# A change to a kernel

A Trainium2 kernel in raw Bass. Each change is traced through the code before it is run; then its result is given, and at the end why.

## The inputs

From the reference program:

~~~python
kernel_name = 'mk_flamingo_gated_d1_seqx_r4_ee61b5'
~~~

The reference program's inputs, by name, type and shape:

~~~text
x: float32 [4, 512, 256]
ctx_1024: float32 [4, 512, 256]
g_xattn: float32 [1]
g_ffn: float32 [1]
L0_xattn_W_proj: float32 [256, 256]
L0_xattn_b_proj: float32 [256]
L0_ffn_Wg: float32 [8, 256]
L0_ffn_W1: float32 [8, 512, 256]
L0_ffn_W2: float32 [8, 512, 256]
L0_ffn_W3: float32 [8, 256, 512]
~~~

## The kernel

This version passes the check below. Parts that the changes do not touch are left out, as marked.

~~~python
from contextlib import ExitStack
import numpy as np
import concourse.bass as bass
from concourse import mybir
F32 = mybir.dt.float32
BF16 = mybir.dt.bfloat16
F16 = mybir.dt.float16
U32 = mybir.dt.uint32
I32 = mybir.dt.int32
ALU = mybir.AluOpType
ACT = mybir.ActivationFunctionType
AX = mybir.AxisListType
P = 128
B, T, D = 4, 512, 256
H, HD, WINDOW = 16, 16, 64
E, FI, TOPK = 8, 512, 2
NTOK = B * T
TPB = T // P
NT = NTOK // P
DB, FB = D // P, FI // P
EPS = 1e-5
Q_SCALE = 1.0 / HD ** 0.5
QUAD = 32
BAND = QUAD + 2 * WINDOW
PARTS = 6 * HD
ROWS = PARTS + 3
GROUP = 4
NG = H // GROUP
SLOTS_OF = (((0, 1, 2), (3, 5), (4,)), ((2, 3, 4), (1, 5), (0,)))
NEG = -1e30
REGION = NTOK + P
NTILES = NTOK * TOPK // P + E - 1
SPARE = E - 1
DROWS = SPARE + 1
ROW = D + 2
CHUNK = DB * FI
NCHUNKS = 3 * E
X_SCALE = 2.0 ** 11
SPLIT_ORDER = [chunk for i in range(E) for chunk in ((0, i), (1 + i // (E // 2), i % (E // 2)))]
SPLIT_ORDER += [(w, e) for w in (1, 2) for e in range(E // 2, E)]
STAGED = [i for i, (w, _) in enumerate(SPLIT_ORDER) if w]
PLACES = 6
def stage_of(i):
    n = STAGED.index(i)
    return n % PLACES, n // PLACES + 1, STAGED[n - PLACES] if n >= PLACES else None
C_ID, C_MS, C_MT = 0, P, P + 3 * BAND
C_UP = C_MT + 2 * P
C_ONE = C_UP + P
NCB = C_ONE + P
F_ID, F_ONE = 0, P
C_IOTA, C_REG = 2 * P, 2 * P + E
C_TILE = C_REG + E
C_DEST = C_TILE + NTILES
C_HALF = C_DEST + NT
C_P = C_HALF + NTILES
NCF = C_P + 1
SHEADS = [(0, 3), (3, 3), (6, 2)]
NS = DB * len(SHEADS)
def max_unit(i):
    half, i = divmod(i, NS * TPB // 2)
    k, n = SHEADS[i % len(SHEADS)]
    return i // len(SHEADS), range(DB * k + half, DB * (k + n) + half - 1, DB)
P_BUFS = 3
def constants():
# ... lines 65 to 67 left out
    for kind in range(3):
# ... lines 69 to 95 left out
    pad[:, :, D] = (NTOK + spare[:, None] * P + p[None, :]).astype(np.int32).view(np.float32)
    return c, np.ascontiguousarray(cb), pad
SCAN_UNIT = ((8, 9, 10, 11, 12, 13, 14, 15), (2, 4, 12, 13, 14, 15), (2, 4, 6, 7, 9, 10, 11, 12, 13, 14))
SCANS = [(b, v) for b, units in enumerate(SCAN_UNIT) for v in units]
PREPARE = ({1: ["kpart1", "ln1"], 2: ["xn"], 3: ["ksplit", "qturn"], 6: ["qpart1"], 7: ["qsplit"], 8: ["xbias"], 9: ["even"]},
           {6: ["ln1"], 7: ["xn"], 8: ["kpart1", "qturn"], 9: ["ksplit", "qpart1"], 10: ["qsplit"], 11: ["even"],
            12: ["xbias"]})
def heads_of(g):
    first = DB * GROUP * (g % 2) + g // 2
    return range(first, first + DB * GROUP - 1, DB)
def prepare(b, names):
    made = {"even": ("stack", b, 0), "kpart1": ("part1", b, 0), "ksplit": ("split", b, 0), "qpart1": ("part1", b, 1), "qsplit": ("split", b, 1)}
    return [made.get(name, (name, b)) for name in names]
def schedule():
    steps = [("ln1", 0), ("xn", 0), ("qturn", 0), ("part1", 0, 0), ("split", 0, 0), ("part1", 0, 1), ("split", 0, 1),
             ("stack", 0, 0), ("part1", 1, 0), ("split", 1, 0), ("vcopy", 0)]
    smax = [("smax", 0, u) for u in range(NS * TPB)]
    steps += smax[0:10] + [("ln1", 1)] + smax[10:]
    steps += [("mrow", 0), ("mturn", 0), ("xn", 1), ("qturn", 1), ("part1", 1, 1), ("split", 1, 1), ("stack", 1, 0),
              ("stack", 1, 1), ("bias",)]
    second = {4: [("vcopy", 1), ("xbias", 0)], 6: [("xbias", 1)]}
    splits = 0
    for b in range(B):
        first, last = (5, 13) if b == 0 else (0, 12)
        taken = 0
        for v in range(4 * NG):
            due = taken
            if b + 1 < B and first <= v:
                due = min(NS * TPB, -(-NS * TPB * (v + 1 - first) // (last - first)))
            banks = [("smax", b + 1, u) for u in range(taken, due)]
            taken = due
            steps.append(("score", b, v, 0))
            if b == B - 1 and splits:
                steps.append(("wlow", splits - 1))
            steps += banks[0:1]
# ... lines 131 to 151 left out
            if b < B - 1:
                steps += [("wscan", i) for i in range(NCHUNKS) if SCANS[i] == (b, v)]
                again = [i for i in range(NCHUNKS) if SCANS[i] == (b, v) or b == 1 and v == 0 and SCANS[i][0] == 0]
                steps += [("wload", i + E) for i in again if i + E < NCHUNKS and (b or not again)]
                if b == B - 2:
                    steps += {15: [("wpower",)]}.get(v, [])
            else:
                steps += {0: [("wturn",)], 1: [("wcast",)]}.get(v, [])
                if v >= 2:
                    steps.append(("whigh", splits))
                    splits += 1
            if b == B - 2 and v == 8:
                steps.append(("wstage",))
            if b + 2 < B:
                steps += prepare(b + 2, PREPARE[b].get(v, []))
            if b == 0:
                steps += second.get(v, [])
    steps.append(("pv", B - 1, 4 * NG - 1))
    steps.append(("yout", B - 1, NG - 1))
    b = B - 1
    highs, lows = iter(range(splits, NCHUNKS)), iter(range(splits - 1, NCHUNKS))
    last = ["high", "low", ("yturn", b, NG - 1), ("ynorm", b, NG - 1), ("pturn", b, 0), ("pturn", b, 1), "high", "high", "high",
            "low", ("proj", b, 0), ("proj", b, 1), ("ln2", b, 0), ("ln2", b, 1), ("xn2", b, 0), ("gturn", b, 0), ("xn2", b, 1),
            "high", ("gate", b, 0), ("gturn", b, 1), ("gate", b, 1), ("top2", b, 0), ("gates", b, 0), ("rank", b, 0),
            ("send", b, 0), "high", "high", ("scores2", b), ("top2", b, 1), ("gates", b, 1), ("rank", b, 1), ("send", b, 1),
            ("table",)]
    for step in last:
        steps.append(("whigh", next(highs)) if step == "high" else ("wlow", next(lows)) if step == "low" else step)
    steps += [("whigh", i) for i in highs] + [("wlow", i) for i in lows]
    return steps
def by_scalar(step):
    return step[1] < B - 2 or step[1] == B - 1 and step[:3] != ("pturn", B - 1, 0)
def routed(b, part):
    if b == B - 1:
        return TPB // 2 * part, TPB // 2 * (part + 1), b + part
    return 0, TPB, b
def post(b, v):
    steps = [[], [("yturn", b, NG - 1), ("ynorm", b, NG - 1)], [("pturn", b, 0), ("pturn", b, 1)],
             [("proj", b, 0), ("proj", b, 1)], [("ln2", b, 0)], [("xn2", b, 0)], [("gturn", b, 0), ("gturn", b, 1)],
             [("gate", b, 0), ("gate", b, 1)], [("top2", b, 0)], [("rank", b, 0), ("gates", b, 0), ("send", b, 0)]]
    if b == B - 2:
        at = {1: [("yturn", b, NG - 1), ("ynorm", b, NG - 1)], 2: [("pturn", b, 0)], 3: [("proj", b, 0), ("pturn", b, 1)],
              4: [("proj", b, 1)], 5: [("ln2", b, 0)], 6: [("xn2", b, 0)], 8: [("gturn", b, 0)], 9: [("gate", b, 0), ("gturn", b, 1)],
              10: [("gate", b, 1)], 11: [("top2", b, 0)], 13: [("rank", b, 0), ("gates", b, 0), ("send", b, 0)]}
        steps = [at.get(v, []) for v in range(4 * NG)]
    return steps[v] if v < len(steps) else []
def build(nc, x, ctx_in, ctx_t, g_xattn, g_ffn, wp, bp, wg, w1, w2, w3, cst, cstb, pad, ones, out, xs):
    steps = schedule()
    pm_use, freed = {}, {}
    counts = {"pm_free": 0, "ts_ready": 0}
    for step in steps:
        if step[0] in ("wturn", "wcast", "mturn", "yturn", "pturn", "proj", "gturn", "gate", "rank"):
            pm_use[step] = len(pm_use) + 1
            by = "ts_ready" if step[0] in ("pturn", "gturn") and by_scalar(step) else "pm_free"
            counts[by] += 1
            freed[step] = counts[by]
    with ExitStack() as stack:
        def sb(name, shape, dt=F32):
            return stack.enter_context(nc.sbuf_tensor(name, shape, dt))
        def bank(name, n=1):
            return stack.enter_context(nc.psum_tensor(name, [P, 512 * n], F32))
        def sem(name):
            return stack.enter_context(nc.semaphore(name))
        CF, CB = sb("CF", [P, NCF]), sb("CB", [P, NCB], BF16)
        X = sb("X", [P, NT, D])
        C = sb("C", [P, 2, TPB, D])
        VA = sb("VA", [P, 2, TPB, H, 2 * HD])
        XN = sb("XN", [P, TPB, DB, HD, H // DB])
        PART = sb("PART", [P, 2, 3, DB, T], BF16)
        RES = sb("RES", [P, DB, T])
        QS = sb("QS", [P, 2, H, T], BF16)
        KS = sb("KS", [P, 2, H, T], BF16)
        PR = sb("PR", [P, P_BUFS, GROUP, 2 * P])
        W1S = sb("W1S", [P, 1 + E, CHUNK])
        CT = W1S[:, 0, :].rearrange("p (b t) -> p b t", b=DB)
        WRAW = W1S[:, 1:1 + E, :]
        WP, WG, BT = sb("WP", [P, DB, D]), sb("WG", [P, DB, E]), sb("BT", [P, D])
        YS = sb("YS", [P, T])
        YN = sb("YN", [P, TPB, D])
        YR = sb("YR", [P, TPB, GROUP])
        TS = sb("TS", [P, 2, DB, P])
        XR = sb("XR", [P, TPB, TOPK, ROW])
        XRH = [XR[:, :, k, 0:D].bitcast(F16) for k in range(TOPK)]
        XRB = XR[:, :, :, 0:D].bitcast(F16)
# ... lines 236 to 238 left out
        VE, RS, HALF = sb("VE", [P, 2, TPB]), sb("RS", [P, B, TPB]), sb("HALF", [P, TPB])
        VE2, RS2 = sb("VE2", [P, TPB]), sb("RS2", [P, TPB])
        GT = sb("GT", [P, 2])
        TG = sb("TG", [P, 2])
        MX, MR = sb("MX", [P, 2, TPB, H]), sb("MR", [P, TPB, H])
        MS = sb("MS", [P, TPB, 3, H], BF16)
        MT = sb("MT", [3 * H, 2, T], BF16)
        SC = sb("SC", [P, TPB, E])
        M8, I8 = sb("M8", [P, TPB, 8]), sb("I8", [P, TPB, 8], U32)
        IDF = sb("IDF", [P, TPB, TOPK])
        OH = sb("OH", [P, TOPK, TPB, E])
        PICK = sb("PICK", [P, TPB, E])
        AB, AC = sb("AB", [P, TPB, E], BF16), sb("AC", [P, TPB + 1, E], BF16)
        DF = sb("DF", [P, TPB])
        EX = sb("EX", [P, TPB])
        G2 = sb("G2", [P, TPB, TOPK])
        SLOT, HIT = sb("SLOT", [P, TPB, E]), sb("HIT", [P, TPB, E])
        POSF, POS = sb("POSF", [P, TPB, TOPK]), sb("POS", [P, TPB, TOPK], U32)
        MXW, MW = sb("MXW", [P, 3, E]), sb("MW", [P, 3])
        WE = sb("WE", [P, 3], I32)
        EM, DG = sb("EM", [3, 1]), sb("DG", [3, 3])
        WE2 = sb("WE2", [P, 3])
        UP = sb("UP", [P, 3], I32)
        DOWN = sb("DOWN", [P, 3])
        PPOS = sb("PPOS", [1, E], I32)
        CNT, TIL, END = sb("CNT", [P, E]), sb("TIL", [P, E], I32), sb("END", [P, E])
        TILF, ONE8 = sb("TILF", [P, E]), sb("ONE8", [P, E])
        late = VA[0:1, 0, :, :, :].rearrange("p t h c -> p (t h c)")
        PAST, BEF = (late[:, NTILES * E * i:NTILES * E * (i + 1)].rearrange("p (j e) -> p j e", e=E) for i in range(2))
        TE, TB, TR = sb("TE", [1, NTILES]), sb("TB", [1, NTILES]), sb("TR", [1, NTILES])
        TX, TN = sb("TX", [1, 3, NTILES], I32), sb("TN", [1, NTILES], I32)
        XG = sb("XG", [P, NTILES, 2])
        WF = [W1S[:, :, :].rearrange("p e i -> p (e i)").bitcast(F16),
              KS[:, :, :, :].rearrange("p a h t -> p (a h t)").bitcast(F16),
              QS[:, :, :, :].rearrange("p a h t -> p (a h t)").bitcast(F16)]
        arena = VA[:, :, :, :, :].rearrange("p a t h c -> p (a t h c)")
        parts = PART[:, :, :, :, :].rearrange("p s n b t -> p (s n b t)").bitcast(F32)
        STAGE = [XN[:, :, :, :, :].rearrange("p t b c h -> p (t b c h)")] + [
            parts[:, CHUNK * i:CHUNK * (i + 1)] for i in range(3)] + [
            C[:, i, :, :].rearrange("p t d -> p (t d)") for i in range(2)]
        SIL = arena[:, 0:2 * FI].rearrange("p (n i) -> p n i", n=2)
        HS = arena[:, 2 * FI:4 * FI].rearrange("p (n i) -> p n i", n=2)
        HH = arena[:, 4 * FI:8 * FI].bitcast(F16).rearrange("p (n s i) -> p n s i", n=4, s=2)
        arena2 = PR[:, :, :, :].rearrange("p a h t -> p (a h t)")
        XT = arena2[:, 0:4 * D].bitcast(F16).rearrange("p (n s b t) -> p n s b t", n=4, s=2, b=DB)
        YO = arena2[:, 4 * D:8 * D].rearrange("p (n d) -> p n d", n=4)
        YX, GS = YN[:, 0:2, :], YN[:, 2, 0:NTILES]
        HT = [half.bitcast(F16).rearrange("p (n s b t) -> p n s b t", n=2, s=2, b=FB)[:, i]
              for half in (W1S[:, E, :], arena2[:, 8 * D:12 * D]) for i in range(2)]
        PT = [bank("PT0"), bank("PT1")]
        PS = [bank("PS0"), bank("PS1")]
        PK = [bank("PK0"), bank("PK1")]
        PY = bank("PY")
        PM = bank("PM")
        tail = {("pturn", B - 1, 0): PT[0], ("pturn", B - 1, 1): PT[1], ("proj", B - 1, 0): PS[0],
                ("proj", B - 1, 1): PS[1], ("gturn", B - 1, 0): PK[0], ("gturn", B - 1, 1): PK[1],
                ("gate", B - 1, 0): PM, ("gate", B - 1, 1): PY,
                ("rank", B - 1, 0): PT[0], ("rank", B - 1, 1): PT[1]}
        for half in range(2):
            tail["pturn", B - 2, half] = tail["gturn", B - 2, half] = PT[half]
# ... lines 299 to 305 left out
        def bank_of(step):
            return tail.get(step, turns.get(step, PM))
        def ts_of(step):
            if step[1] >= B - 2:
                return tail_ts[step[2]]
            return TS if step[2] == 0 else C[:, step[1] % 2, 0:2, :].rearrange("p t (b q) -> p t b q", b=DB)
        P1, P2 = [PT[0], PS[0]], [PT[1], PS[1]]
        PYO = [PY, PM]
# ... lines 314 to 320 left out
        var_ready, rstd_ready, var2_ready, rstd2_ready = (sem(n) for n in (
            "var_ready", "rstd_ready", "var2_ready", "rstd2_ready"))
        ct_in = [sem(f"ct_in{b}") for b in range(B)]
        xn_ready, q_turned, v_ready, x_biased = sem("xn_ready"), sem("q_turned"), sem("v_ready"), sem("x_biased")
# ... lines 325 to 327 left out
        first_in, ts_ready = sem("k_first_in"), sem("ts_ready")
        s_ready, max_taken = sem("s_ready"), sem("max_taken")
        mrow_ready = sem("mrow_ready")
        mrow_in = [sem("mrow_in0"), sem("mrow_in1")]
        k_ready, exp_ready, pv_done = sem("k_ready"), sem("exp_ready"), sem("pv_done")
        y_out = sem("y_out")
        pm_full, pm_free = sem("pm_full"), sem("pm_free")
        xn2_ready, sel_ready, pos_ready, sent = sem("xn2_ready"), sem("sel_ready"), sem("pos_ready"), sem("sent")
        rows_copied = sem("rows_copied")
        diff_ready, ediff_ready = sem("diff_ready"), sem("ediff_ready")
        ends_ready = sem("ends_ready")
        w_raw_in = [sem(f"w_raw_in{e}") for e in range(E)]
        stage_in = [sem(f"stage_in{i}") for i in range(PLACES)]
        w_scanned, w_power, em_ready, scales_ready, w_high, w_low = (sem(n) for n in (
            "w_scanned", "w_power", "em_ready", "scales_ready", "w_high", "w_low"))
        gates_ready = sem("gates_ready")
        xhigh_ready, xlow_ready = sem("xhigh_ready"), sem("xlow_ready")
        table_ready, tile_admitted = sem("table_ready"), sem("tile_admitted")
        xt_in = [sem(f"xt_in{i}") for i in range(4)]
        xg_in = [sem(f"xg_in{i}") for i in range(8)]
        ht_in = [sem(f"ht_in{i}") for i in range(4)]
        f_h1, f_sil, f_h2, f_hs, f_high, f_low, f_y, f_yo = (sem(n) for n in (
            "f_h1", "f_sil", "f_h2", "f_hs", "f_high", "f_low", "f_y", "f_yo"))
        f_gate, f_cross = sem("f_gate"), sem("f_cross")
        x_out, silu_loaded = sem("x_out"), sem("silu_loaded")
        f_added = [sem("f_added0"), sem("f_added1")]
        ident = CF[:, F_ID:F_ID + P]
        ident_b = CB[:, C_ID:C_ID + P]
        block = stack.enter_context(nc.Block())
        def raw(i):
            w, e = SPLIT_ORDER[i]
            return WRAW[:, e, :] if w == 0 else STAGE[stage_of(i)[0]]
        def keys_of(t, j):
            lo = P * t + QUAD * j - WINDOW
            return max(0, -lo), min(BAND, T - lo), lo
        def max_bank(i):
            return PS[i % 2], i - 1
        def queries_of(kt):
            lo, hi = max(0, P * kt - WINDOW), min(T, P * kt + P + WINDOW)
            return lo, hi, lo - (P * kt - WINDOW)
        def stack_part(queue, b, side, part, slots, half):
            if part == 0:
                queue.wait_ge(part1_ready[side], b + 1)
            else:
                queue.wait_ge(parts_ready[side], 2 * b + part)
            for slot in slots:
                queue.dma_start((KS, QS)[side][slot:PARTS:PARTS // HD, b % 2, half:H:DB, :],
                                PART[:, side, part, half, :]).then_inc(stack_in[side][half], 16)
        def stacks_landed(engine, b, side, half):
            if side == 0:
                engine.wait_ge(first_in, 96)
            if side == 1 or b > 0:
                engine.wait_ge(stack_in[side][half], 96 * (b + side))
        def pad_rows(queue, experts):
            queue.wait_ge(ends_ready, 1)
            for e in experts:
                row = queue.value_load(PPOS[0:1, e:e + 1], min_val=e * REGION, max_val=e * REGION + NTOK)
                queue.dma_start(xs[bass.ds(row, P), :], pad[e]).then_inc(spare_out, 16)
        @block.sync
        def _(sp):
            def load_x(b):
                sp.dma_start(X[:, b * TPB:(b + 1) * TPB, :], x[b * T:(b + 1) * T, :].rearrange(
                    "(t p) d -> p t d", p=P)).then_inc(x_in[b], 16)
            def load_ctx(b):
                sp.dma_start(C[:, b % 2, :, :], ctx_in[b * T:(b + 1) * T, :].rearrange(
                    "(t p) d -> p t d", p=P)).then_inc(ctx_in_ready[b], 16)
            def load_turned(b):
                sp.dma_start(CT[:, :, :], ctx_t[:, :, b * T:(b + 1) * T]).then_inc(ct_in[b], 16)
            def stage(i):
                w, e = SPLIT_ORDER[i]
                sp.dma_start(STAGE[stage_of(i)[0]], (w1, w2, w3)[w][:, e].rearrange(
                    "p b i -> p (b i)")).then_inc(stage_in[stage_of(i)[0]], 16)
            load_x(0)
            sp.dma_start(CF[:, :], cst[:, :]).then_inc(const_in, 16)
            load_turned(0)
            sp.dma_start(CB[:, :].bitcast(I32), cstb[:, :]).then_inc(cb_in, 16)
            for step in steps:
# ... lines 405 to 409 left out
                elif step[0] == "wstage":
                    sp.wait_ge(q_turned, 4 * B)
                    stage(STAGED[0])
                    for side in range(2):
                        for half in range(2):
                            stacks_landed(sp, B - 1, side, half)
                    for i in STAGED[1:4]:
                        stage(i)
                    sp.wait_ge(v_ready, B)
                    sp.wait_ge(ts_ready, freed["gturn", B - 3, 1])
                    sp.wait_ge(pm_free, freed["gate", B - 3, 1])
                    for i in STAGED[4:PLACES]:
                        stage(i)
                elif step[0] == "whigh" and SPLIT_ORDER[step[1]][0] > 0:
                    n = STAGED.index(step[1]) + PLACES
                    if n < len(STAGED):
                        sp.wait_ge(w_low, step[1] + 1)
                        stage(STAGED[n])
                if step[0] == "split" and step[2] == 0 and step[1] + 1 < B:
                    b = step[1]
                    if b > 1:
                        sp.wait_ge(parts_ready[0], 2 * b + 1)
                        load_turned(b + 1)
                elif step == ("stack", 0, 0):
                    for part, slots in enumerate(SLOTS_OF[0]):
                        if part == 0:
                            sp.wait_ge(part1_ready[0], 1)
                        else:
                            sp.wait_ge(parts_ready[0], part)
                        for slot in slots:
# ... lines 440 to 487 left out
            def row_of(j):
                return sp.value_load(TX[0:1, 0, j:j + 1], min_val=0, max_val=(E * REGION + (SPARE - 1) * P))
            def load(j, row):
                sp.dma_start_transpose(XT[:, j % 4, :, :, :].rearrange("p s b t -> p (s b) t"),
                                       xs[bass.ds(row, P), 0:D].bitcast(F16)).then_inc(xt_in[j % 4], 16)
            def turn_h(j):
                if j >= 4:
                    sp.wait_ge(f_y, j - 3)
                sp.wait_ge(f_low, j + 1)
                sp.dma_start_transpose(HT[j % 4][:, :, :, :].rearrange("p s b t -> p (s b) t"),
                                       HH[:, j % 4, :, :].rearrange("p s i -> p (s i)")).then_inc(ht_in[j % 4], 16)
            for j in range(4):
                load(j, row_of(j))
            for j in range(NTILES):
                row = row_of(j + 4) if j + 4 < NTILES else None
                turn_h(j)
                if row is not None:
                    load(j + 4, row)
            sp.wait_ge(x_out, 16 * (B + 1))
            for r in range(2):
                sp.wait_ge(f_added[r], 16 * ((NTILES + 1 - r) // 2))
        @block.gpsimd
        def _(pool):
            done = [0]
            def chain(ins):
                done[0] += 1
                ins.then_inc(pool_step, 1)
                pool.wait_ge(pool_step, done[0])
# ... lines 516 to 519 left out
            for step in steps:
                kind = step[0]
                if kind == "ln1":
                    b = step[1]
                    pool.wait_ge(var_ready, b + 1)
                    pool.tensor_tensor(RS[:, b, :], VE[:, b % 2, :], HALF[:, :], ALU.pow).then_inc(rstd_ready, 1)
                elif kind == "vcopy":
                    b = step[1]
                    pool.wait_ge(ctx_in_ready[b], 16)
                    if b == 0:
                        pool.memset(VA[:, :, :, :, HD:2 * HD], 1.0).then_inc(setup_done, 1)
                    if b >= 2:
                        pool.wait_ge(pv_done, 16 * (b - 1))
                    pool.tensor_copy(VA[:, b % 2, :, :, 0:HD], C[:, b % 2, :, :].rearrange(
                        "p t (h c) -> p t h c", h=H)).then_inc(v_ready, 1)
# ... lines 535 to 549 left out
                                       ALU.add).then_inc(x_biased, 1)
                elif kind == "ln2":
                    b = step[1]
                    t0, t1, n = routed(*step[1:])
                    pool.wait_ge(var2_ready, n + 1)
                    pool.tensor_tensor(RS2[:, t0:t1], VE2[:, t0:t1], HALF[:, t0:t1], ALU.pow).then_inc(rstd2_ready, 1)
                    pool.dma_start(out[b * T + t0 * P:b * T + t1 * P, :].rearrange("(t p) d -> p t d", p=P),
                                   X[:, TPB * b + t0:TPB * b + t1, :]).then_inc(x_out, 16)
                elif kind == "gturn" and step[2] == 1 and step[1] < B - 1:
                    b = step[1]
                    pool.wait_ge(xlow_ready, b + 1)
                    pool.tensor_copy(XRH[1][:, :, D:2 * D], XRH[0][:, :, D:2 * D]).then_inc(rows_copied, 1)
                elif kind == "send":
                    b = step[1]
                    t0, t1, n = routed(*step[1:])
                    pool.wait_ge(pos_ready, n + 1)
                    pool.wait_ge(gates_ready, n + 1)
# ... lines 567 to 573 left out
            def scatter(j):
                before = pool.value_load(TX[0:1, 2, j:j + 1], min_val=16, max_val=16 * NTILES) if j else None
                pool.wait_ge(f_yo, j + 1)
                if j >= 2:
                    pool.wait_ge(f_added[j % 2], 16 * (j // 2))
                if j:
                    pool.wait_ge(f_added[(j + 1) % 2], before)
                pool.sem_inc(tile_admitted, 1)
                pool.indirect_dma_start(out[:, :], bass.IndirectOffsetOnAxis(XG[:, j, 0:1].bitcast(U32), 0),
                                        YO[:, j % 4, :], None, compute_op=ALU.add).then_inc(f_added[j % 2], 16)
            pool.wait_ge(table_ready, 1)
            pool.wait_ge(x_out, 16 * (B + 1))
            for j in range(NTILES):
                scatter(j)
        @block.scalar
        def _(act):
            for step in steps:
                kind = step[0]
                if kind in ("pturn", "gturn") and by_scalar(step):
                    act.wait_ge(pm_full, pm_use[step])
                    if step[1] < B - 2 and step[2] == 1:
                        act.wait_ge(v_ready, step[1] + 3)
                    nc.scalar.activation(ts_of(step)[:, :, :, :], bank_of(step)[:, :].rearrange(
                        "p (t b q) -> p t b q", t=2, b=DB), ACT.Copy).then_inc(ts_ready, 1)
                if kind == "part1":
                    b, side = step[1:]
                    for half in range(2 if b else 0):
                        stacks_landed(act, b - 1, side, half)
                    if side == 0:
# ... lines 603 to 621 left out
                elif kind == "score":
# ... lines 623 to 626 left out
                    if n >= P_BUFS and pair == 0:
                        act.wait_ge(pv_done, n - P_BUFS + 1)
                    act.wait_ge(k_ready, 2 * n + pair + 1)
                    nc.scalar.activation(
# ... lines 631 to 633 left out
                elif kind == "yout":
                    b, g = step[1:]
                    act.wait_ge(pv_done, 16 * b + 4 * g + 4)
                    if b + g > 0:
                        before = 4 * b + g - 1
                        act.wait_ge(pm_free, freed["yturn", before // NG, before % NG])
                    nc.scalar.activation(YS[:, :], PY[:, :], ACT.Copy).then_inc(y_out, 1)
                elif kind == "gturn":
# ... lines 642 to 652 left out
                elif kind == "whigh":
                    i = step[1]
                    w, e = SPLIT_ORDER[i]
                    if i == 0:
                        act.wait_ge(scales_ready, 1)
                    if i == STAGED[0]:
                        act.wait_ge(k_ready, 32 * (B - 1))
                    if i == 2 * E:
                        act.wait_ge(k_ready, 32 * B)
                    if w == 0:
                        if e >= 1:
                            act.wait_ge(w_low, SPLIT_ORDER.index((0, e - 1)) + 1)
                    else:
                        act.wait_ge(stage_in[stage_of(i)[0]], 16 * stage_of(i)[1])
                    nc.scalar.activation(WF[w][:, 2 * CHUNK * e:2 * CHUNK * e + CHUNK], raw(i), ACT.Copy,
                                         scale=UP[:, w:w + 1].bitcast(F32)).then_inc(w_high, 1)
                elif kind == "top2":
                    t0, t1, n = routed(*step[1:])
                    act.wait_ge(diff_ready, n + 1)
                    nc.scalar.activation(EX[:, t0:t1], DF[:, t0:t1], ACT.Exp).then_inc(ediff_ready, 1)
            act.wait_ge(gates_ready, B + 1)
            nc.scalar.activation(EX[:, 0:1], HALF[:, 0:1], ACT.Silu).then_inc(silu_loaded, 1)
            pad_rows(act, range(E // 2, E))
            def beside(j):
                row = act.value_load(TX[0:1, 0, j:j + 1], min_val=0, max_val=(E * REGION + (SPARE - 1) * P))
                act.dma_start(XG[:, j, :], xs[bass.ds(row, P), D:D + 2]).then_inc(xg_in[j % 8], 16)
            def silu(j):
                act.wait_ge(f_h1, j + 1)
                nc.scalar.activation(SIL[:, j % 2, :], P1[j % 2][:, :], ACT.Silu, scale=DOWN[:, 0:1]).then_inc(f_sil, 1)
            def high(j):
                act.wait_ge(f_hs, j + 1)
                if j >= 4:
                    act.wait_ge(ht_in[j % 4], 16 * (j // 4))
                nc.scalar.activation(HH[:, j % 4, 0, :], HS[:, j % 2, :], ACT.Copy).then_inc(f_high, 1)
            def cross(j):
                act.wait_ge(f_y, j + 1)
                act.wait_ge(f_gate, j + 1)
                if j >= 2:
                    act.wait_ge(f_yo, j - 1)
                nc.scalar.activation(YX[:, j % 2, :], PYO[j % 2][:, D:2 * D], ACT.Copy,
                                     scale=GS[:, j:j + 1]).then_inc(f_cross, 1)
# ... lines 694 to 710 left out
        def _(dve):
            done = [0]
            use = [0]
            def chain(ins):
                done[0] += 1
                ins.then_inc(dve_step, 1)
                dve.wait_ge(dve_step, done[0])
            def pm_used():
                use[0] += 1
                dve.wait_ge(pm_full, pm_use[("yturn",) + step[1:] if step[0] == "ynorm" else step])
            def table():
                chain(nc.vector.tensor_scalar(TIL[:, :], CNT[:, :], 1.0 / P, (P - 1) / P - (P - 1) / (2 * P),
                                              ALU.mult, ALU.add))
# ... lines 724 to 743 left out
            for step in steps:
# ... lines 745 to 783 left out
                elif kind == "smax":
# ... lines 785 to 788 left out
                    nc.vector.tensor_reduce(
                        MX[:, b % 2, t, heads.start:heads.stop:DB],
                        max_bank(i)[0][:, 0:nh * BAND].rearrange("p (h c) -> p h c", h=nh),
                        AX.X, ALU.max).then_inc(max_taken, 1)
                elif kind == "mrow":
                    b = step[1]
                    m = MX[:, b % 2, :, :]
                    dve.wait_ge(max_taken, NS * 4 * (b + 1))
                    chain(nc.vector.tensor_scalar(MS[:, :, 0, :], m, -1.0, None, ALU.mult))
                    chain(nc.vector.scalar_tensor_tensor(out=MR[:, :, :], in0=m, scalar=-1.0, in1=MS[:, :, 0, :],
# ... lines 799 to 832 left out
                elif kind == "ln2":
# ... lines 834 to 840 left out
                    chain(last)
                    nc.vector.tensor_scalar(VE2[:, t0:t1], MV2[:, t0:t1, 1], EPS, None, ALU.add).then_inc(var2_ready, 1)
                elif kind == "xn2":
                    b = step[1]
# ... lines 845 to 974 left out
            def product(j):
                dve.wait_ge(f_sil, j + 1)
                dve.wait_ge(f_h2, j + 1)
                nc.vector.scalar_tensor_tensor(out=HS[:, j % 2, :], in0=P2[j % 2][:, :], scalar=DOWN[:, 1:2],
                                               in1=SIL[:, j % 2, :], op0=ALU.mult, op1=ALU.mult).then_inc(f_hs, 1)
                dve.wait_ge(f_high, j + 1)
                nc.vector.tensor_tensor(HH[:, j % 4, 1, :], HS[:, j % 2, :], HH[:, j % 4, 0, :],
                                        ALU.subtract).then_inc(f_low, 1)
            def gate(j):
                dve.wait_ge(xg_in[j % 8], 16 * (j // 8 + 1))
                nc.vector.tensor_scalar(GS[:, j:j + 1], XG[:, j, 1:2], DOWN[:, 2:3], None, ALU.mult).then_inc(f_gate, 1)
            def gated(j):
                if j >= 4:
                    dve.wait_ge(f_added[j % 2], 16 * ((j - 4) // 2 + 1))
                dve.wait_ge(f_cross, j + 1)
                dve.wait_ge(f_gate, j + 1)
                nc.vector.scalar_tensor_tensor(out=YO[:, j % 4, :], in0=PYO[j % 2][:, 0:D], scalar=GS[:, j:j + 1],
                                               in1=YX[:, j % 2, :], op0=ALU.mult, op1=ALU.add).then_inc(f_yo, 1)
            for j in range(NTILES + 3):
                if j < NTILES:
                    product(j)
                    gate(j)
                if j >= 3:
                    gated(j - 3)
        @block.tensor
        def _(pe):
            last_use = [0]
            def pm_take(step):
                if last_use[0]:
                    pe.wait_ge(pm_free, last_use[0])
                last_use[0] = freed[step]
            def keep_warm(n, bank_=PY):
                for _ in range(n):
                    nc.tensor.matmul(bank_[:, :], ident_b, CB[:, 0:512], start=True, stop=True)
            idle = {("pv", B - 1, 4 * NG - 1): (3, PK[0]), ("yturn", B - 1, NG - 1): (3, PK[0]),
                    ("pturn", B - 1, 1): (3, PK[0]), ("proj", B - 1, 1): (10, PK[0]), ("gturn", B - 1, 1): (3, PS[0])}
            pe.wait_ge(const_in, 16)
            for before, step in zip([None] + steps, steps + [None]):
                if before in idle:
                    keep_warm(*idle[before])
                if step is None:
                    break
                kind = step[0]
                if kind == "qturn":
                    b = step[1]
                    if b:
                        pe.wait_ge(parts_ready[1], 2 * b - 1)
                    if b >= 3:
                        pe.wait_ge(ts_ready, freed["gturn", b - 3, 1])
                        pe.wait_ge(pm_free, freed["gate", b - 3, 1])
                    for t in range(TPB):
                        pe.wait_ge(xn_ready, 4 * b + t + 1)
                        for blk in range(DB):
                            last = nc.tensor.transpose(PT[blk][:, t * P:(t + 1) * P],
                                                       XN[:, t, blk, :, :].rearrange("p c h -> p (c h)"), ident)
                        last.then_inc(q_turned, 1)
                elif kind == "smax":
                    b, (t, heads) = step[1], max_unit(step[2])
                    if step == ("smax", 0, 0):
                        pe.wait_ge(cb_in, 16)
                        keep_warm(6)
                        pe.wait_ge(parts_ready[1], 2)
                        keep_warm(10)
                    if step[2] % (NS * TPB // 2) == 0:
                        for side in range(2):
                            stacks_landed(pe, b, side, step[2] // (NS * TPB // 2))
                    mask = CB[:, C_MS + BAND * (0 if t == 0 else 2 if t == TPB - 1 else 1):][:, 0:BAND]
                    left = 2 * QUAD if t == 0 else QUAD
                    right = BAND - (2 * QUAD if t == TPB - 1 else QUAD)
                    i = NS * TPB * b + step[2]
                    nh = len(heads)
                    bank_, taken = max_bank(i)
                    if taken > 0:
                        pe.wait_ge(max_taken, taken)
                    s = bank_[:, 0:nh * BAND].rearrange("p (h c) -> p h c", h=nh)
                    for n, (c0, c1) in enumerate(((0, left), (right, BAND))):
# ... lines 1051 to 1100 left out
                elif kind == "pv":
# ... lines 1102 to 1111 left out
                    for h in range(GROUP):
                        last = nc.tensor.matmul(PY[QUAD * h:QUAD * (h + 1), lo:hi],
                                                VA[:, b % 2, kt, heads_of(g)[h], :],
                                                PR[:, n % P_BUFS, h, 0:hi - lo], start=(kt == 0),
                                                stop=(kt == TPB - 1), skip_group_check=True)
                    last.then_inc(pv_done, 1)
                elif kind == "yturn":
                    b, g = step[1:]
# ... lines 1120 to 1124 left out
                elif kind in ("pturn", "gturn"):
                    b, half = step[1:]
                    if kind == "pturn":
                        pe.wait_ge(pm_free, freed["yturn", b, NG - 1])
                        if b + 2 < B:
                            pe.wait_ge(parts_ready[1], 2 * (b + 2) + 1)
                    else:
                        pe.wait_ge(xn2_ready, 4 * b + (2 * half + 2 if b == B - 1 else 4))
                        if b < B - 2:
                            pe.wait_ge(ts_ready, freed["pturn", b, 1])
                            pe.wait_ge(pm_free, freed["proj", b, 1])
                    for t in range(2):
                        src = YN[:, 2 * half + t, :] if kind == "pturn" else XN2[:, 2 * half + t, :]
# ... lines 1138 to 1141 left out
                elif kind in ("proj", "gate"):
                    if step in (("proj", 0, 0), ("gate", 0, 0)):
                        pe.wait_ge(w_in, 32)
                    turn = ("pturn" if kind == "proj" else "gturn", step[1], step[2])
                    pe.wait_ge(ts_ready if by_scalar(turn) else pm_free, freed[turn])
                    if bank_of(step) is PM and step not in tail:
                        pm_take(step)
# ... lines 1149 to 1168 left out
            def expert(j):
                return pe.value_load(TX[0:1, 1, bass.ds(j, 1)], min_val=0, max_val=E - 1)
            def products(bank_, turned, blocks, w, e, n, done):
                pairs = [(blk, s, t) for blk in range(blocks) for s, t in ((0, 0), (0, 1), (1, 0))]
                for i, (blk, s, t) in enumerate(pairs):
                    last = nc.tensor.matmul(bank_[:, 0:n], turned[:, s, blk, :],
                                            WF[w][:, bass.ds(e * (2 * CHUNK) + t * CHUNK + blk * n, n)],
                                            start=(i == 0), stop=(i == len(pairs) - 1))
                last.then_inc(done, 1)
            def output_products(bank_, turned, e):
                w = WF[2][:, bass.ds(e * (2 * CHUNK), 2 * CHUNK)].rearrange("p (t k) -> p t k", t=2)
                both = bank_[:, :].rearrange("p (t d) -> p t d", t=2)
                for blk in range(FB):
                    nc.tensor.matmul(both, turned[:, 0, blk, :], w[:, :, blk * D:(blk + 1) * D], start=(blk == 0),
                                     stop=False, skip_group_check=True)
                    last = nc.tensor.matmul(both[:, 1, :], turned[:, 1, blk, :], w[:, 0, blk * D:(blk + 1) * D],
                                            start=False, stop=(blk == FB - 1), skip_group_check=True)
                last.then_inc(f_y, 1)
            def hidden(j, r, e):
                pe.wait_ge(xt_in[r % 4], 4 * (j - r % 4) + 16)
                products(P1[r % 2], XT[:, r % 4], DB, 0, e, FI, f_h1)
                products(P2[r % 2], XT[:, r % 4], DB, 1, e, FI, f_h2)
            def outputs(j, r, e):
                pe.wait_ge(ht_in[r % 4], 4 * (j - r % 4) + 16)
                output_products(PYO[r % 2], HT[r % 4], e)
# ... lines 1194 to 1196 left out
            keep_warm(8)
            pe.wait_ge(w_low, SPLIT_ORDER.index((2, E // 2)))
            first = [expert(j) for j in range(3)]
            hidden(0, 0, first[0])
# ... lines 1201 to 1203 left out
            def steady(j, r, again=True):
                e_next, e = expert(j + 3), expert(j)
                pe.wait_ge(f_hs, j + 2)
                hidden(j + 3, r + 3, e_next)
                if again:
                    pe.wait_ge(f_yo, j - 1)
                outputs(j, r, e)
# ... lines 1211 to 1223 left out
_OUT = (B, T, D)
def kernel(**inputs):
# ... lines 1226 to 1228 left out
    def rows(w, blocks):
        w = np.swapaxes(w, -1, -2)
        w = w.reshape(*w.shape[:-2], blocks, P, w.shape[-1])
        return np.ascontiguousarray(np.moveaxis(w, -2, 0))
# ... lines 1233 to 1252 left out
    args = {k: nc.dram_tensor(k, v.shape, mybir.dt.from_np(v.dtype), kind="ExternalInput").ap()
            for k, v in arrays.items()}
    out = nc.dram_tensor("out", (NTOK + DROWS * P, D), F32, kind="ExternalOutput").ap()
    xs = nc.dram_tensor("xs", (E * REGION + SPARE * P, ROW), F32, kind="Internal").ap()
# ... lines 1257 to 1260 left out
~~~

## The check

Each version is built for the chip and then run in the instruction-level simulator with its race detector on. The run must end, and the outputs must be finite and agree with the reference within bounds. A version can fail by a data race, a semaphore race, a deadlock, NaN or inf, wrong values, a read of memory that it has not written, or a refusal by the build. The simulator fills memory that was never written with NaN and refuses most reads of bytes that still belong to an earlier tile.

## Change 1, to the kernel above

~~~diff
--- before.py
+++ after.py
@@ -42,7 +42,7 @@
 PLACES = 6
 def stage_of(i):
     n = STAGED.index(i)
-    return n % PLACES, n // PLACES + 1, STAGED[n - PLACES] if n >= PLACES else None
+    return (n, 1) if n < PLACES else (n - PLACES, 2) if n < E else (n - 2, 1) if n < E + 4 else (n - E - 2, 2)
 C_ID, C_MS, C_MT = 0, P, P + 3 * BAND
 C_UP = C_MT + 2 * P
 C_ONE = C_UP + P
@@ -110,8 +110,8 @@
     steps = [("ln1", 0), ("xn", 0), ("qturn", 0), ("part1", 0, 0), ("split", 0, 0), ("part1", 0, 1), ("split", 0, 1),
              ("stack", 0, 0), ("part1", 1, 0), ("split", 1, 0), ("vcopy", 0)]
     smax = [("smax", 0, u) for u in range(NS * TPB)]
-    steps += smax[0:10] + [("ln1", 1)] + smax[10:]
-    steps += [("mrow", 0), ("mturn", 0), ("xn", 1), ("qturn", 1), ("part1", 1, 1), ("split", 1, 1), ("stack", 1, 0),
+    steps += smax[0:10] + [("ln1", 1)] + smax[10:16] + [("xn", 1)] + smax[16:]
+    steps += [("mrow", 0), ("mturn", 0), ("qturn", 1), ("part1", 1, 1), ("split", 1, 1), ("stack", 1, 0),
               ("stack", 1, 1), ("bias",)]
     second = {4: [("vcopy", 1), ("xbias", 0)], 6: [("xbias", 1)]}
     splits = 0
@@ -171,10 +171,10 @@
     b = B - 1
     highs, lows = iter(range(splits, NCHUNKS)), iter(range(splits - 1, NCHUNKS))
     last = ["high", "low", ("yturn", b, NG - 1), ("ynorm", b, NG - 1), ("pturn", b, 0), ("pturn", b, 1), "high", "high", "high",
-            "low", ("proj", b, 0), ("proj", b, 1), ("ln2", b, 0), ("ln2", b, 1), ("xn2", b, 0), ("gturn", b, 0), ("xn2", b, 1),
-            "high", ("gate", b, 0), ("gturn", b, 1), ("gate", b, 1), ("top2", b, 0), ("gates", b, 0), ("rank", b, 0),
-            ("send", b, 0), "high", "high", ("scores2", b), ("top2", b, 1), ("gates", b, 1), ("rank", b, 1), ("send", b, 1),
-            ("table",)]
+            "low", ("proj", b, 0), ("ln2", b, 0), ("proj", b, 1), ("xn2", b, 0), ("ln2", b, 1), ("gturn", b, 0), ("xn2", b, 1),
+            "high", ("gate", b, 0), ("gturn", b, 1), ("top2", b, 0), ("ediff", b, 0), ("rank", b, 0), ("gates", b, 0),
+            ("gate", b, 1), ("send", b, 0), "high", "high", ("scores2", b), ("top2", b, 1), ("ediff", b, 1), ("rank", b, 1),
+            ("gates", b, 1), ("send", b, 1), ("table",)]
     for step in last:
         steps.append(("whigh", next(highs)) if step == "high" else ("wlow", next(lows)) if step == "low" else step)
     steps += [("whigh", i) for i in highs] + [("wlow", i) for i in lows]
@@ -188,11 +188,11 @@
 def post(b, v):
     steps = [[], [("yturn", b, NG - 1), ("ynorm", b, NG - 1)], [("pturn", b, 0), ("pturn", b, 1)],
              [("proj", b, 0), ("proj", b, 1)], [("ln2", b, 0)], [("xn2", b, 0)], [("gturn", b, 0), ("gturn", b, 1)],
-             [("gate", b, 0), ("gate", b, 1)], [("top2", b, 0)], [("rank", b, 0), ("gates", b, 0), ("send", b, 0)]]
+             [("gate", b, 0), ("gate", b, 1)], [("top2", b, 0)], [("rank", b, 0), ("ediff", b, 0)], [("gates", b, 0), ("send", b, 0)]]
     if b == B - 2:
         at = {1: [("yturn", b, NG - 1), ("ynorm", b, NG - 1)], 2: [("pturn", b, 0)], 3: [("proj", b, 0), ("pturn", b, 1)],
               4: [("proj", b, 1)], 5: [("ln2", b, 0)], 6: [("xn2", b, 0)], 8: [("gturn", b, 0)], 9: [("gate", b, 0), ("gturn", b, 1)],
-              10: [("gate", b, 1)], 11: [("top2", b, 0)], 13: [("rank", b, 0), ("gates", b, 0), ("send", b, 0)]}
+              10: [("gate", b, 1)], 11: [("top2", b, 0)], 12: [("rank", b, 0), ("ediff", b, 0)], 13: [("gates", b, 0), ("send", b, 0)]}
         steps = [at.get(v, []) for v in range(4 * NG)]
     return steps[v] if v < len(steps) else []
 def build(nc, x, ctx_in, ctx_t, g_xattn, g_ffn, wp, bp, wg, w1, w2, w3, cst, cstb, pad, ones, out, xs):
@@ -263,7 +263,7 @@
         PPOS = sb("PPOS", [1, E], I32)
         CNT, TIL, END = sb("CNT", [P, E]), sb("TIL", [P, E], I32), sb("END", [P, E])
         TILF, ONE8 = sb("TILF", [P, E]), sb("ONE8", [P, E])
-        late = VA[0:1, 0, :, :, :].rearrange("p t h c -> p (t h c)")
+        late = PR[0:1, :, :, :].rearrange("p a h t -> p (a h t)")
         PAST, BEF = (late[:, NTILES * E * i:NTILES * E * (i + 1)].rearrange("p (j e) -> p j e", e=E) for i in range(2))
         TE, TB, TR = sb("TE", [1, NTILES]), sb("TB", [1, NTILES]), sb("TR", [1, NTILES])
         TX, TN = sb("TX", [1, 3, NTILES], I32), sb("TN", [1, NTILES], I32)
@@ -275,7 +275,8 @@
         parts = PART[:, :, :, :, :].rearrange("p s n b t -> p (s n b t)").bitcast(F32)
         STAGE = [XN[:, :, :, :, :].rearrange("p t b c h -> p (t b c h)")] + [
             parts[:, CHUNK * i:CHUNK * (i + 1)] for i in range(3)] + [
-            C[:, i, :, :].rearrange("p t d -> p (t d)") for i in range(2)]
+            C[:, i, :, :].rearrange("p t d -> p (t d)") for i in range(2)] + [
+            arena[:, CHUNK * i:CHUNK * (i + 1)] for i in range(4)]
         SIL = arena[:, 0:2 * FI].rearrange("p (n i) -> p n i", n=2)
         HS = arena[:, 2 * FI:4 * FI].rearrange("p (n i) -> p n i", n=2)
         HH = arena[:, 4 * FI:8 * FI].bitcast(F16).rearrange("p (n s i) -> p n s i", n=4, s=2)
@@ -337,7 +338,7 @@
         diff_ready, ediff_ready = sem("diff_ready"), sem("ediff_ready")
         ends_ready = sem("ends_ready")
         w_raw_in = [sem(f"w_raw_in{e}") for e in range(E)]
-        stage_in = [sem(f"stage_in{i}") for i in range(PLACES)]
+        stage_in = [sem(f"stage_in{i}") for i in range(PLACES + 4)]
         w_scanned, w_power, em_ready, scales_ready, w_high, w_low = (sem(n) for n in (
             "w_scanned", "w_power", "em_ready", "scales_ready", "w_high", "w_low"))
         gates_ready = sem("gates_ready")
@@ -349,7 +350,7 @@
         f_h1, f_sil, f_h2, f_hs, f_high, f_low, f_y, f_yo = (sem(n) for n in (
             "f_h1", "f_sil", "f_h2", "f_hs", "f_high", "f_low", "f_y", "f_yo"))
         f_gate, f_cross = sem("f_gate"), sem("f_cross")
-        x_out, silu_loaded = sem("x_out"), sem("silu_loaded")
+        x_out, x_last, silu_loaded = sem("x_out"), sem("x_last"), sem("silu_loaded")
         f_added = [sem("f_added0"), sem("f_added1")]
         ident = CF[:, F_ID:F_ID + P]
         ident_b = CB[:, C_ID:C_ID + P]
@@ -361,6 +362,8 @@
             lo = P * t + QUAD * j - WINDOW
             return max(0, -lo), min(BAND, T - lo), lo
         def max_bank(i):
+            if i < NS * TPB:
+                return (PS + PT)[i % 4], i - 3
             return PS[i % 2], i - 1
         def queries_of(kt):
             lo, hi = max(0, P * kt - WINDOW), min(T, P * kt + P + WINDOW)
@@ -421,10 +424,19 @@
                     for i in STAGED[4:PLACES]:
                         stage(i)
                 elif step[0] == "whigh" and SPLIT_ORDER[step[1]][0] > 0:
-                    n = STAGED.index(step[1]) + PLACES
-                    if n < len(STAGED):
+                    n = STAGED.index(step[1])
+                    if n < PLACES:
                         sp.wait_ge(w_low, step[1] + 1)
-                        stage(STAGED[n])
+                        stage(STAGED[n + PLACES if n < E - PLACES else n + E + 2])
+                elif step[0] == "ln2" and step[1] == B - 1:
+                    t0, t1, n = routed(*step[1:])
+                    sp.wait_ge(var2_ready, n + 1)
+                    sp.dma_start(out[(B - 1) * T + t0 * P:(B - 1) * T + t1 * P, :].rearrange("(t p) d -> p t d", p=P),
+                                 X[:, TPB * (B - 1) + t0:TPB * (B - 1) + t1, :]).then_inc(x_last, 16)
+                elif step == ("yout", B - 1, NG - 1):
+                    sp.wait_ge(pv_done, 16 * B)
+                    for i in STAGED[E:E + 4]:
+                        stage(i)
                 if step[0] == "split" and step[2] == 0 and step[1] + 1 < B:
                     b = step[1]
                     if b > 1:
@@ -503,7 +515,8 @@
                 turn_h(j)
                 if row is not None:
                     load(j + 4, row)
-            sp.wait_ge(x_out, 16 * (B + 1))
+            sp.wait_ge(x_out, 16 * (B - 1))
+            sp.wait_ge(x_last, 32)
             for r in range(2):
                 sp.wait_ge(f_added[r], 16 * ((NTILES + 1 - r) // 2))
         @block.gpsimd
@@ -553,8 +566,9 @@
                     t0, t1, n = routed(*step[1:])
                     pool.wait_ge(var2_ready, n + 1)
                     pool.tensor_tensor(RS2[:, t0:t1], VE2[:, t0:t1], HALF[:, t0:t1], ALU.pow).then_inc(rstd2_ready, 1)
-                    pool.dma_start(out[b * T + t0 * P:b * T + t1 * P, :].rearrange("(t p) d -> p t d", p=P),
-                                   X[:, TPB * b + t0:TPB * b + t1, :]).then_inc(x_out, 16)
+                    if b < B - 1:
+                        pool.dma_start(out[b * T:(b + 1) * T, :].rearrange("(t p) d -> p t d", p=P),
+                                       X[:, TPB * b:TPB * (b + 1), :]).then_inc(x_out, 16)
                 elif kind == "gturn" and step[2] == 1 and step[1] < B - 1:
                     b = step[1]
                     pool.wait_ge(xlow_ready, b + 1)
@@ -582,7 +596,8 @@
                 pool.indirect_dma_start(out[:, :], bass.IndirectOffsetOnAxis(XG[:, j, 0:1].bitcast(U32), 0),
                                         YO[:, j % 4, :], None, compute_op=ALU.add).then_inc(f_added[j % 2], 16)
             pool.wait_ge(table_ready, 1)
-            pool.wait_ge(x_out, 16 * (B + 1))
+            pool.wait_ge(x_out, 16 * (B - 1))
+            pool.wait_ge(x_last, 32)
             for j in range(NTILES):
                 scatter(j)
         @block.scalar
@@ -666,7 +681,7 @@
                         act.wait_ge(stage_in[stage_of(i)[0]], 16 * stage_of(i)[1])
                     nc.scalar.activation(WF[w][:, 2 * CHUNK * e:2 * CHUNK * e + CHUNK], raw(i), ACT.Copy,
                                          scale=UP[:, w:w + 1].bitcast(F32)).then_inc(w_high, 1)
-                elif kind == "top2":
+                elif kind == "ediff":
                     t0, t1, n = routed(*step[1:])
                     act.wait_ge(diff_ready, n + 1)
                     nc.scalar.activation(EX[:, t0:t1], DF[:, t0:t1], ACT.Exp).then_inc(ediff_ready, 1)
@@ -1007,7 +1022,7 @@
                 for _ in range(n):
                     nc.tensor.matmul(bank_[:, :], ident_b, CB[:, 0:512], start=True, stop=True)
             idle = {("pv", B - 1, 4 * NG - 1): (3, PK[0]), ("yturn", B - 1, NG - 1): (3, PK[0]),
-                    ("pturn", B - 1, 1): (3, PK[0]), ("proj", B - 1, 1): (10, PK[0]), ("gturn", B - 1, 1): (3, PS[0])}
+                    ("pturn", B - 1, 1): (3, PK[0]), ("proj", B - 1, 1): (8, PK[0]), ("gturn", B - 1, 1): (3, PS[0])}
             pe.wait_ge(const_in, 16)
             for before, step in zip([None] + steps, steps + [None]):
                 if before in idle:
@@ -1019,6 +1034,8 @@
                     b = step[1]
                     if b:
                         pe.wait_ge(parts_ready[1], 2 * b - 1)
+                    if b == 1:
+                        pe.wait_ge(max_taken, NS * TPB)
                     if b >= 3:
                         pe.wait_ge(ts_ready, freed["gturn", b - 3, 1])
                         pe.wait_ge(pm_free, freed["gate", b - 3, 1])
@@ -1028,13 +1045,15 @@
                             last = nc.tensor.transpose(PT[blk][:, t * P:(t + 1) * P],
                                                        XN[:, t, blk, :, :].rearrange("p c h -> p (c h)"), ident)
                         last.then_inc(q_turned, 1)
+                    if b == 1:
+                        keep_warm(4)
                 elif kind == "smax":
                     b, (t, heads) = step[1], max_unit(step[2])
                     if step == ("smax", 0, 0):
                         pe.wait_ge(cb_in, 16)
                         keep_warm(6)
                         pe.wait_ge(parts_ready[1], 2)
-                        keep_warm(10)
+                        keep_warm(17)
                     if step[2] % (NS * TPB // 2) == 0:
                         for side in range(2):
                             stacks_landed(pe, b, side, step[2] // (NS * TPB // 2))
~~~

### Trace

1. The hunks in order.
 - `stage_of`: new place and count map.
 - `schedule`: ("xn", 1) moves to after smax unit 15.
 - `last`: proj/ln2/xn2 interleaved, ("gate", b, 1) after rank 0, new "ediff" steps.
 - `post`: ediff split from gates/send.
 - `late`: PAST/BEF move from VA to PR.
 - `STAGE`/`stage_in`: four places in `arena` (VA).
 - `x_last`: new semaphore.
 - `max_bank`: batch 0 uses PS0, PS1, PT0, PT1.
 - sync: new staging rules, the last batch's X store, staging at the last yout, final waits.
 - gpsimd: X store only for b < 3, changed waits.
 - scalar: Exp moves from top2 to ediff.
 - tensor: `max_taken` wait in qturn 1, warm-up counts.

2. Staging map. SPLIT_ORDER has 24 chunks. STAGED is i = 1, 3, ..., 15 (n = 0..7), 16..19 (n = 8..11, weights (1,4..7)), 20..23 (n = 12..15, weights (2,4..7)). The map gives n 0..5 to places 0..5 with count 1; n 6, 7 to places 0, 1 with count 2; n 8..11 to places 6..9 with count 1; n 12..15 to places 2..5 with count 2. The stager, with `n + PLACES if n < E - PLACES else n + E + 2`, sends 0→6, 1→7, 2→12, ..., 5→15. Place 2 is refilled by n = 12 and `stage_of` says place 2; 15 goes to place 5. `STAGED[E:E + 4]` is n = 8..11, places 6..9. Every n is loaded once, in the place it is read from.

3. Is a place refilled while still read? `sp.wait_ge(w_low, step[1] + 1)` means the low half of that chunk is done, and it follows the high half. So both readers have finished, and the first load has landed because whigh waited 16. The second count of 32 is met only by both full DMAs.

4. Can SP's order deadlock? In batch 3, whigh 0..13 run at v = 2..15 and wlow(splits-1) one v later. SP waits for w_low at i = 1, 3, ..., 11, and wlow 11 comes at v = 14. None of those needs a later SP action: places 0..5 were loaded at wstage, and i = 13 (n = 6) was loaded when n = 0 finished. At the last yout SP waits pv_done 64, which PE reaches at the pv step just before. Whigh 16 comes later in `last`. No cycle.

5. The arena as stage. `arena` is 2*4*16*32 = 4096 floats, exactly four chunks of 1024. `sp.wait_ge(pv_done, 16 * B)` is 64, the last pv, and pv is the printed reader of VA; the pool's writes precede pv through v_ready. SIL, HS and HH lie on the same 4096 floats. Can Silu overwrite a raw chunk? PE does `pe.wait_ge(w_low, SPLIT_ORDER.index((2, E // 2)))` = 20 before hidden(0), so chunks 0..19 are finished, and the arena chunks are just 16..19. Chunks 20..23 lie in places 2..5, outside the arena. The number fits exactly. Whether `tail_ts` or XN2 lies in VA is in left-out lines; XN2 serves batches 0 and 1 while both VA halves are in use, and nothing printed places either there.

6. PAST/BEF. NTILES = 32 + 7 = 39, so 2*39*8 = 624 floats of PR's 3072, on partition 0, F32 as before. PR's last reader is pv; DVE reaches table after ynorm of batch 3, which follows yturn, y_out and pv_done. The bytes overlap XT (first 1024 floats). XT is written by SP transposes whose row is read from TX, the table's product. The table's inner lines and SP's wait are left out; the natural order, TX finished last, separates them.

7. `max_bank`. NS = 6, NS*TPB = 24. Unit 0: PS0, taken -3, no wait. Unit 2: PT0, first use. Unit 4: PS0, waits max_taken 1, meaning unit 0 is read. Unit 23: PT1, waits 20, and unit 19 is read. Unit 24: PS0, waits 23, last user unit 20. Unit 25: PS1, waits 24. DVE calls the same function for its read. So a PE write and a DVE read never share a bank.

8. Is PT0 free at unit 2? Before unit 0, PE does `pe.wait_ge(parts_ready[1], 2)`. The passing qturn reuses PT on `2 * b - 1`, so 2 is stronger, and batch 0's q split is finished. Qturn 1 then writes PT after `pe.wait_ge(max_taken, NS * TPB)` = 24; DVE reaches all 24 without qturn 1. Closed both ways.

9. xn 1 in the middle of smax. DVE needs rstd_ready 2; ln1 1 is after unit 9 for DVE and pool alike, earlier than xn 1. XN's old contents were read by qturn 0, which precedes smax 0 on PE and feeds the q split. PE does not need xn 1 to issue smax; it only waits up to three or four units ahead. `keep_warm(4)` writes PY before the first pv, and CB was waited for at smax 0.

10. `last`. pm_use and freed are recomputed from steps, so moving gate 1 behind rank 0 renumbers both sides. PE: gate 0, gturn 1, rank 0 (needs top2 0), gate 1. DVE: gate 0, top2 0, rank 0, gates 0, gate 1. Scalar: gturn 1 copy, then ediff 0. Does top2 0 need gate 1? `routed` gives tiles 0..1 for part 0, so it does not. Banks are separate: gate 0 PM, gate 1 PY, rank 0 PT0. PE needs xn2_ready 14 for gturn 0, given by xn2 0. ln2 0 needs only tiles 0, 1 from proj 0. The warm-up into PS0 after gturn 1 follows xn2_ready 16, hence after DVE has read proj 0.

11. ediff. Scalar waits diff_ready n+1 from top2, one step or more earlier; gates follows ediff in post, in `at` (12, 13) and in `last`. `steps` for post now has 11 entries, all v < 16. Rank before gates was already the order in post. Send comes after both and waits for both.

12. X store. Old x_out total was 80 = 3 + 2 DMAs; now 48 plus x_last 32. SP waits var2_ready n+1 = 4 then 5, the wait pool used, so X is final. The scatter waits for both totals, so accumulation on `out` follows every store. Five added semaphores leave the total below the 256 on the core, of which some are reserved. The Trainium skill's DMA page says only the full count proves landing; both waits take the full sum.

13. Weighing. No printed line yields a fault. The riskiest new access is the staging of chunks 16..19 over VA; pv_done 64 closes its start and w_low 20 its end. The remaining risk is in left-out lines: the table's order against XT, and `tail_ts`. The forecast is that this version passes.

Verdict before the run: it passes the check (chance of passing: 85 in 100).

### Result

The version passed the check. It also gave the right result on a Trainium2 chip.

## Why change 1 passed

A near version failed with a data race:

~~~text
RaceCondition: Single-core race (core 0)
WRITE(VA) without proper synchronization with prior op READ(VA) which is DVE instruction #520, but this WRITE is only synchronized with DVE instructions through #519.
Prior Instruction I-4396 : DVE TensorScalarPtr wait:S[w_high]>=21 out=[dt.float16@QS_set+9216:[[16384, 128], [1, 1024]]] in=[dt.float32@VA_set:[[4096, 128], [1, 1024]], dt.float32@UP_set+2:[[3, 128], [1, 1]], dt.float16@QS_set+8192:[[16384, 128], [1, 1024]]] op0=AluOpType.mult reverse0=False op1=AluOpType.subtract reverse1=False apply_transpose=False is_tensor_scalar_addr=False is_scalar_tensor_tensor=True is_tensor_tensor_scan=False negate_second_output=False  update:S[w_low]++1
[cut]
~~~

From that version to this one:

~~~diff
--- before.py
+++ after.py
@@ -43,5 +43,5 @@
 def stage_of(i):
     n = STAGED.index(i)
-    return (n % PLACES, n // PLACES + 1) if n < 2 * PLACES else (n - PLACES, 1)
+    return (n, 1) if n < PLACES else (n - PLACES, 2) if n < E else (n - 2, 1) if n < E + 4 else (n - E - 2, 2)
 C_ID, C_MS, C_MT = 0, P, P + 3 * BAND
 C_UP = C_MT + 2 * P
@@ -339,5 +339,5 @@
         ends_ready = sem("ends_ready")
         w_raw_in = [sem(f"w_raw_in{e}") for e in range(E)]
-        stage_in = [sem(f"stage_in{i}") for i in range(len(STAGED) - PLACES)]
+        stage_in = [sem(f"stage_in{i}") for i in range(PLACES + 4)]
         w_scanned, w_power, em_ready, scales_ready, w_high, w_low = (sem(n) for n in (
             "w_scanned", "w_power", "em_ready", "scales_ready", "w_high", "w_low"))
@@ -425,8 +425,8 @@
                         stage(i)
                 elif step[0] == "whigh" and SPLIT_ORDER[step[1]][0] > 0:
-                    n = STAGED.index(step[1]) + PLACES
-                    if n < 2 * PLACES:
+                    n = STAGED.index(step[1])
+                    if n < PLACES:
                         sp.wait_ge(w_low, step[1] + 1)
-                        stage(STAGED[n])
+                        stage(STAGED[n + PLACES if n < E - PLACES else n + E + 2])
                 elif step[0] == "ln2" and step[1] == B - 1:
                     t0, t1, n = routed(*step[1:])
@@ -436,5 +436,5 @@
                 elif step == ("yout", B - 1, NG - 1):
                     sp.wait_ge(pv_done, 16 * B)
-                    for i in STAGED[2 * PLACES:]:
+                    for i in STAGED[E:E + 4]:
                         stage(i)
                 if step[0] == "split" and step[2] == 0 and step[1] + 1 < B:
~~~

The riskiest access is the loading of four raw weight chunks into `arena`, bytes that `SIL`, `HS` and `HH` take over. PE starts the expert tiles after `pe.wait_ge(w_low, SPLIT_ORDER.index((2, E // 2)))`, which is 20: the low halves of chunks 0 to 19 are then done, those of 20 to 23 perhaps not. Here `for i in STAGED[E:E + 4]` sends n = 8 to 11, chunks 16 to 19, to places 6 to 9, so the wait covers every reader of the arena. `pv_done` at 64 orders the loads behind the last pv.

The near version differs exactly there. Its `stage_of` put n = 12 to 15, chunks 20 to 23, in places 6 to 9, and `STAGED[2 * PLACES:]` loaded them. The message's DVE instruction #520 waits `w_high` >= 21, reads 1024 floats at the start of VA and writes QS at 9216 = 2 * 1024 * 4 + 1024: the low half of chunk 20, weight 2, expert 4. The VA write was ordered with DVE only through #519, as a wait for `w_low` 20 gives. The writer is cut from the message; it is likely the first Silu into `SIL`. The deciding rule, from code and message: the wait's count must include the last reader of the reused bytes.

The trace in hindsight. The forecast was right. Step 5 decided it: it compared `w_low` 20 with the chunks placed in the arena, 16 to 19, and noted that 20 to 23 lie in places 2 to 5. The near version's race is the fault which that comparison excludes. Recounted, the place map of step 2, the waits 1, 20, 23 and 24 of step 7, the 624 floats of step 6 and the totals 48 and 32 of step 12 all hold. 

Step 6 rested on left-out table lines and a guessed order, and step 5 left `tail_ts` and XN2 open; the pass settles both for the simulator, and the right result on the chip agrees. The need of ln2 0 for proj 0 alone, in step 10, also rested on left-out lines.

To carry over. When staging buffers are laid over memory that a later phase reuses, list which chunks land there and check that the count which admits the later phase covers the last read of each of them.
